# A change to a kernel

A Trainium2 kernel in raw Bass. Each change is traced through the code before it is run; then its result is given, and at the end why.

## The inputs

From the reference program:

~~~python
kernel_name = 'mk_decoder_postln_d1_seqx_r4_b69df2'
~~~

The reference program's inputs, by name, type and shape:

~~~text
x: float32 [4, 1024, 256]
ctx_1024: float32 [4, 77, 256]
L0_attn_Wq: float32 [256, 256]
L0_attn_bq: float32 [256]
L0_attn_Wk: float32 [256, 64]
L0_attn_bk: float32 [64]
L0_attn_Wv: float32 [256, 64]
L0_attn_bv: float32 [64]
L0_attn_Wo: float32 [256, 256]
L0_attn_bo: float32 [256]
L0_xattn_Wq: float32 [256, 256]
L0_xattn_bq: float32 [256]
L0_xattn_Wk: float32 [256, 256]
L0_xattn_bk: float32 [256]
L0_xattn_Wv: float32 [256, 256]
L0_xattn_bv: float32 [256]
L0_xattn_Wo: float32 [256, 256]
L0_xattn_bo: float32 [256]
L0_ffn_w1: float32 [1024, 256]
L0_ffn_b1: float32 [1024]
L0_ffn_w2: float32 [256, 1024]
L0_ffn_b2: float32 [256]
~~~

## The kernel

This version passes the check below. Parts that the changes do not touch are left out, as marked.

~~~python
from contextlib import ExitStack
import concourse.bass as bass
import numpy as np
from concourse import mybir
ALU = mybir.AluOpType
ACT = mybir.ActivationFunctionType
F32 = mybir.dt.float32
BF16 = mybir.dt.bfloat16
AX_X = mybir.AxisListType.X
ROPMAX = bass.bass_isa.ReduceOp.max
P = 128
B, T, D = 4, 1024, 256
NH, NKV, HD = 16, 4, 16
NG = 4
HG = NH // NG
HALF = HD // 2
CT = 77
H = 1024
TH = 512
KC = D // P
NT = TH // P
# ... lines 22 to 30 left out
BLOCKS = 6
ROWS = BLOCKS * HD
VW = 2 * HD
K_PART_OF_BLOCK = (0, 0, 0, 1, 1, 2)
Q_PARTS_OF_RUN = (3, 2, 1)
def program(nc, io, out):
    def dram(name, shape, dt):
        return nc.dram_tensor(name, shape, dt).ap()
    scratch = dict(
        q_parts=dram("q_parts", [B, PARTS, 2, NG, HALF, HG, T], BF16),
        k_rep=dram("k_rep", [B, BLOCKS, 2, NG, HALF, T], BF16),
        v_ones=dram("v_ones", [B, NG, P, T // P, VW], F32),
        xq_parts=dram("xq_parts", [B, PARTS, KC, NG // KC, HD, HG, T], BF16),
        xk_rep=dram("xk_rep", [NG, ROWS, HG, B, CT], BF16),
# ... lines 45 to 64 left out
class Maker:
# ... lines 66 to 68 left out
    def sb(self, name, shape, dt=F32):
        return self.ctx.enter_context(self.nc.sbuf_tensor(f"{self.prefix}_{name}", shape, dt))
    def ps(self, name, shape):
        return self.ctx.enter_context(self.nc.psum_tensor(f"{self.prefix}_{name}", shape, F32))
    def sem(self, name):
        s = self.keep.enter_context(self.nc.semaphore(f"{self.prefix}_{name}"))
        self.sems.append(s)
# ... lines 76 to 88 left out
def project(nc, io, scratch, ident):
    with ExitStack() as ctx:
# ... lines 91 to 98 left out
        q_trig = m.sb("q_trig", [P, 3, T])
# ... lines 100 to 143 left out
        def _(sp):
# ... lines 145 to 185 left out
            def half(b, u, after):
                if after >= 2:
# ... lines 188 to 191 left out
            for blk, part in enumerate(K_PART_OF_BLOCK):
# ... lines 193 to 202 left out
        def _(pe):
            pe.wait_ge(q_w_in, 16)
            with pe.Fori(0, B) as b:
                for u in range(2):
                    pe.wait_ge(x_in[u], b * 16 + 16)
                    pe.wait_ge(q_taken, before(b, u))
                    for a in range(2):
                        for c in range(KC):
                            mm = pe.matmul(q_ps[:, u, a, :], wq[:, c, a, :], xT[:, u, c, :],
                                           start=(c == 0), stop=(c == KC - 1))
                    mm.then_inc(q_done, 1)
                    pe.wait_ge(kv_w_in, 32)
                    pe.wait_ge(k_taken, before(b, u))
                    for a in range(2):
                        for c in range(KC):
                            for s in range(NT):
                                mm = pe.matmul(k_ps[32 * s:32 * s + 32, u, a * P:(a + 1) * P],
                                               wk[:, c, a, :], xT[:, u, c, s * P:(s + 1) * P],
                                               start=(c == 0), stop=(c == KC - 1), tile_position=(0, 32 * s))
                    mm.then_inc(k_done, 1)
                    pe.wait_ge(v_taken, before(b, u))
                    for s in range(NT):
                        for c in range(KC):
                            mm = pe.matmul(v_ps[:, u, s * 64:(s + 1) * 64], xT[:, u, c, s * P:(s + 1) * P],
                                           wv[:, c, :], start=(c == 0), stop=(c == KC - 1))
                    mm.then_inc(v_done, 1)
            pe.wait_ge(ctx_in, 6 * 16)
            pe.wait_ge(q_taken, 2 * B + 2)
            for m_ in range(KC):
                for c in range(KC):
                    mm = pe.matmul(q_ps[:, 0, m_, 0:B * CT], wxk[:, c, m_ * P:(m_ + 1) * P], cT[:, c, :],
                                   start=(c == 0), stop=(c == KC - 1))
            mm.then_inc(xk_mm, 1)
            for b in range(B):
                if b == 2:
                    pe.wait_ge(xv_done, 2)
                for c in range(KC):
                    mm = pe.matmul(q_ps[0:CT, 1, b % 2, 0:D], cT[:, c, b * CT:(b + 1) * CT], wxv[:, c, :],
                                   start=(c == 0), stop=(c == KC - 1))
                mm.then_inc(xv_mm, 1)
        @block.scalar
        def _(act):
            act.wait_ge(trig_in, 5 * 16)
            with act.Fori(0, B) as b:
                for u in range(2):
                    act.wait_ge(stored[u], b * N_STORES + N_STORES)
                    act.wait_ge(q_done, done(b, u))
                    for a in range(2):
                        last = nc.scalar.activation(ab[:, u, a, :], q_ps[:, u, a, :], ACT.Identity,
                                                    bias=q_bias[:, a:a + 1])
                    last.then_inc(q_taken, 1)
                    act.wait_ge(k_done, done(b, u))
                    for a in range(2):
                        last = nc.scalar.activation(kab[:, u, a, :], k_ps[:, u, a * P:(a + 1) * P],
                                                    ACT.Identity, bias=k_bias[:, a:a + 1])
                    last.then_inc(k_taken, 1)
            act.wait_ge(xk_mm, 1)
            for c in range(KC):
                last = nc.scalar.activation(xk[:, c, :], q_ps[:, 0, c, 0:B * CT], ACT.Identity,
                                            bias=xk_bias[:, c:c + 1])
            last.then_inc(xk_taken, 1)
# ... lines 264 to 268 left out
        def _(pool):
# ... lines 270 to 283 left out
                    nc.gpsimd.tensor_tensor(k_rot[:, u, 0], k_by_cs[:, u, 0], k_by_cs[:, u, 1], ALU.subtract)
                    nc.gpsimd.tensor_tensor(k_rot[:, u, 1], k_by_sc[:, u, 0], k_by_sc[:, u, 1],
                                            ALU.subtract).then_inc(k_rot_done, 1)
                    pool.wait_ge(k_rot_done, done(b, u))
                    pool.sem_inc(k_seen, 1)
                    nc.gpsimd.tensor_scalar(k_blk[:, u, 0], k_rot[:, u], 1.0, None, ALU.mult).then_inc(k_p1_done, 1)
                    pool.wait_ge(k_p1_done, done(b, u))
                    nc.gpsimd.tensor_tensor(k_rest[:, u], k_rot[:, u], k_blk[:, u, 0],
                                            ALU.subtract).then_inc(k_rest_done, 1)
                    pool.wait_ge(k_rest_done, done(b, u))
                    pool.sem_inc(k_seen, 1)
                    nc.gpsimd.tensor_scalar(k_blk[:, u, 3], k_rest[:, u], 1.0, None, ALU.mult).then_inc(k_p2_done, 1)
                    pool.wait_ge(k_p2_done, done(b, u))
                    nc.gpsimd.tensor_tensor(k_blk[:, u, 5], k_rest[:, u], k_blk[:, u, 3],
                                            ALU.subtract).then_inc(k_p3_done, 1)
        @block.vector
        def _(dve):
            dve.wait_ge(trig_in, 5 * 16)
            dve.wait_ge(ones_done, 3)
            with dve.Fori(0, B) as b:
                for u in range(2):
                    t = slice(u * TH, (u + 1) * TH)
                    dve.wait_ge(q_taken, done(b, u))
                    nc.vector.tensor_tensor(by_cs[:, u], ab[:, u], q_trig[:, 0:2, t], ALU.mult).then_inc(cs_done, 1)
                    dve.wait_ge(cs_done, done(b, u))
                    nc.vector.tensor_tensor(rot[:, u, 0], by_cs[:, u, 0], by_cs[:, u, 1], ALU.subtract)
                    dve.wait_ge(v_done, done(b, u))
                    nc.vector.tensor_tensor(
                        v_st[:, u, :, :, 0:HD].rearrange("p g k d -> p k g d"),
                        v_ps[:, u, 0:NT * NKV * HD].rearrange("p (k g d) -> p k g d", k=NT, g=NKV),
                        v_bias[:, :].rearrange("p (a g d) -> p a g d", a=1, g=NKV).broadcast_to([P, NT, NKV, HD]),
                        ALU.add).then_inc(v_taken, 1)
                    dve.wait_ge(sc_done, done(b, u))
                    nc.vector.tensor_tensor(rot[:, u, 1], by_sc[:, u, 0], by_sc[:, u, 1],
                                            ALU.subtract).then_inc(rot_done, 1)
                    dve.wait_ge(rot_done, done(b, u))
                    nc.vector.tensor_copy(parts[:, u, 0], rot[:, u]).then_inc(p1_done, 1)
                    dve.wait_ge(p1_done, done(b, u))
                    nc.vector.tensor_tensor(rest[:, u], rot[:, u], parts[:, u, 0], ALU.subtract).then_inc(rest_done, 1)
                    dve.wait_ge(rest_done, done(b, u))
                    nc.vector.tensor_copy(parts[:, u, 1], rest[:, u]).then_inc(p2_done, 1)
                    dve.wait_ge(p2_done, done(b, u))
                    nc.vector.tensor_tensor(parts[:, u, 2], rest[:, u], parts[:, u, 1],
                                            ALU.subtract).then_inc(p3_done, 1)
                    dve.wait_ge(k_p2_done, done(b, u))
                    nc.vector.tensor_copy(k_blk[:, u, 1], k_blk[:, u, 0])
                    nc.vector.tensor_copy(k_blk[:, u, 2], k_blk[:, u, 0])
                    nc.vector.tensor_copy(k_blk[:, u, 4], k_blk[:, u, 3]).then_inc(k_copied, 1)
            dve.wait_ge(ctx_in, 6 * 16)
            dve.wait_ge(xk_p1, 1)
            nc.vector.tensor_tensor(xk_rest[:, :, :], xk[:, :, :], xk_pt[:, 0], ALU.subtract).then_inc(xk_r, 1)
            for b in range(B):
                dve.wait_ge(xv_mm, b + 1)
                nc.vector.tensor_tensor(
                    xv_st[0:CT, b, :, 0:HD], q_ps[0:CT, 1, b % 2, 0:D].rearrange("p (h d) -> p h d", h=NH),
                    xv_bias[0:CT, :].rearrange("p (h d) -> p h d", h=NH), ALU.add).then_inc(xv_done, 1)
            dve.wait_ge(xk_p2, 1)
            nc.vector.tensor_tensor(xk_pt[:, 2], xk_rest[:, :, :], xk_pt[:, 1], ALU.subtract).then_inc(xk_p3, 1)
        running.close()
        with nc.Block() as clearing:
            @clearing.sync
            def _(sp):
                for s in m.sems:
                    sp.sem_clear(s)
def causal_units():
    units = []
    for half in range(2):
        diagonal = range(NT * half, NT * half + NT)
        blocks = diagonal if half == 0 else [kb for pair in zip(range(NT), diagonal) for kb in pair]
        for kb in blocks:
# ... lines 354 to 369 stand in the diff
            group(b, g, NG)
    for g in range(NG):
        group(B - 1, g, NG - 1 - g)
def ahead(b, g, k):
# ... lines 374 to 402 stand in the diff
        k_aug = m.sb("k_aug", [P, NG, T], BF16)
# ... lines 404 to 410 stand in the diff
        u_sb = m.sb("u_sb", [P, 2, TH])
        st_ps = m.ps("st_ps", [P, 2, 2, TH])
        mx_ps = m.ps("mx_ps", [P, NMAX, TH])
        u_ps = m.ps("u_ps", [P, TH])
        loaded = [m.sem(f"loaded{g}") for g in range(NG)]
        guard_in = [m.sem(f"guard_in{g}") for g in range(NG)]
        mask_set = m.sem("mask_set")
        consts_set = m.sem("consts_set")
        max_mm = m.sem("max_mm")
        max_taken = m.sem("max_taken")
        max_seen = m.sem("max_seen")
        exp_seen = m.sem("exp_seen")
        low_max = m.sem("low_max")
        row_max_done = m.sem("row_max_done")
        turned = m.sem("turned")
        guard_high = m.sem("guard_high")
        guard_done = m.sem("guard_done")
        scores_done = m.sem("scores_done")
        exp_done = m.sem("exp_done")
        select_done = m.sem("select_done")
        pv_done = m.sem("pv_done")
        u_taken = m.sem("u_taken")
        u_stored = [m.sem(f"u_stored{h}") for h in range(2)]
        N_LOADS = (3 + 1 + 1) * 16
        block = ctx.enter_context(nc.Block())
        @block.sync
        def _(sp):
            sp.sem_inc(exp_done, 2)
            sp.sem_inc(pv_done, NBUF)
            sp.sem_inc(u_taken, 1)
            for s in u_stored:
                sp.sem_inc(s, 16)
            def load(b, g):
                sp.dma_start(k_aug[0:ROWS, g, :], scratch["k_rep"][bass.ds(b, 1), :, :, g].rearrange(
                    "o k a j t -> (o k a) j t")).then_inc(loaded[g], 16)
                q = scratch["q_parts"][bass.ds(b, 1), :, :, g].rearrange("o s a j h t -> (o s a) j (h t)")
                r0 = 0
                for n in Q_PARTS_OF_RUN:
                    sp.dma_start(q_aug[r0:r0 + n * HD, g].rearrange("r h t -> r (h t)"),
                                 q[0:2 * n]).then_inc(loaded[g], 16)
                    r0 += n * HD
                sp.dma_start(v_aug[:, g].rearrange("p k w -> p (k w)"),
                             scratch["v_ones"][bass.ds(b, 1), g].rearrange("o p k w -> (o p) (k w)")
                             ).then_inc(loaded[g], 16)
            def load_guard(b, g):
                sp.wait_ge(guard_done, b * NG + (g + 1))
                for s in range(2):
                    sp.dma_start(q_aug[ROWS + s:ROWS + s + 1, g].rearrange("s h (c t) -> s (h c) t", t=P),
                                 guard[:, s, :]).then_inc(guard_in[g], 16)
            for g in range(3):
                load(0, g)
            load_guard(0, 0)
            def group(b, g, after):
                if after >= 3:
                    if not (isinstance(b, int) and b == 0 and g == 0):
                        sp.wait_ge(pv_done, b * (NG * NU) + (g * NU + NBUF))
                    load(*ahead(b, g, 3))
                if after >= 1:
                    load_guard(*ahead(b, g, 1))
            run_groups(sp, group)
            for s in u_stored:
                sp.wait_ge(s, 16 * (NGRP + 1))
# ... lines 473 to 509 stand in the diff
                                   q_aug[0:ROWS + 2, g, 2 * x + y, half * TH + q0:half * TH + q0 + w],
                                   start=True, stop=True)
                mm.then_inc(scores_done, 1)
            def values(b, g, u):
                half, kb, q0, w, diag = units[u]
                if u in (0, NT):
                    pe.wait_ge(u_taken, b * (NG * 2) + (g * 2 + half + 1))
                if diag:
                    pe.wait_ge(select_done, b * (NG * NDIAG) + (g * NDIAG + sum(x[4] for x in units[:u]) + 1))
                else:
                    pe.wait_ge(exp_done, b * (NG * 2 * NU) + (g * 2 * NU + 2 * u + 4))
                for h in range(HG):
                    mm = pe.matmul(u_ps[32 * h:32 * h + VW, q0:q0 + w], v_aug[:, g, kb, :],
                                   probs[:, u % NBUF, h, 0:w], start=(u in (0, NT)),
# ... lines 524 to 574 stand in the diff
                nc.vector.tensor_tensor(row_max[:, :, NT:2 * NT], part_max[:, :, NT:2 * NT],
                                        part_max[:, :, 2 * NT:3 * NT], ALU.max).then_inc(row_max_done, 1)
# ... lines 577 to 606 stand in the diff
            def exps(b, g, u):
                half, kb, q0, w, _ = units[u]
                act.wait_ge(pv_done, b * (NG * NU) + (g * NU + u + 1))
                for x in range(2):
                    act.wait_ge(scores_done, b * (NG * 2 * NU) + (g * 2 * NU + 2 * u + x + 1))
                    nc.scalar.activation(probs[:, u % NBUF, 2 * x:2 * x + 2, 0:w], st_ps[:, x, :, 0:w],
                                         ACT.Exp, scale=QK_SCALE).then_inc(exp_done, 1)
            def take(b, g, half):
                act.wait_ge(pv_done, b * (NG * NU) + (g * NU + (NT if half == 0 else NU) + NBUF))
                act.wait_ge(u_stored[half], b * (NG * 16) + (g * 16 + 16))
                nc.scalar.activation(u_sb[:, half, :], u_ps[:, :], ACT.Copy).then_inc(u_taken, 1)
                act.wait_ge(u_taken, b * (NG * 2) + (g * 2 + half + 2))
                act.dma_start(scratch["u_self"][bass.ds(b, 1), half, g].rearrange("o p t -> (o p) t"),
                              u_sb[:, half, :]).then_inc(u_stored[half], 16)
            for u in range(2):
                exps(0, 0, u)
            def group(b, g, after):
                for u in range(NU):
                    if u < NU - 2:
                        exps(b, g, u + 2)
                    elif after:
                        exps(*ahead(b, g, 1), u + 2 - NU)
                    if u == NT - 1:
                        take(b, g, 0)
                take(b, g, 1)
            run_groups(act, group)
        @block.gpsimd
        def _(pool):
            pool.memset(mask[:, :], 0.0).then_inc(mask_set, 1)
            pool.wait_ge(mask_set, 1)
            pool.affine_select(out=mask[:, TH - P:TH], in_=mask[:, TH - P:TH], compare_op=ALU.is_ge,
                               fill=MASKED, base=0, pattern=[[-1, P]], channel_multiplier=1).then_inc(mask_set, 1)
            def group(b, g, after):
                for u, (half, kb, q0, w, diag) in enumerate(units):
                    if diag:
                        pool.wait_ge(exp_done, b * (NG * 2 * NU) + (g * 2 * NU + 2 * u + 4))
                        pool.sem_inc(exp_seen, 1)
                        block_probs = probs[:, u % NBUF, :, 0:P]
                        pool.affine_select(out=block_probs, in_=block_probs, compare_op=ALU.is_ge, fill=0.0,
                                           base=0, pattern=[[0, HG], [1, P]],
                                           channel_multiplier=-1).then_inc(select_done, 1)
            run_groups(pool, group)
def invert(nc, keep, name, u, inv):
    with ExitStack() as ctx:
        m = Maker(nc, ctx, keep, name)
        sums = m.sb("sums", [P, TH])
        recip = m.sb("recip", [P, TH])
        sums_in, recip_done, stored = m.sem("sums_in"), m.sem("recip_done"), m.sem("stored")
        block = ctx.enter_context(nc.Block())
        @block.sync
        def _(sp):
            sp.dma_start(sums[:, :], u.rearrange("b f g (h r) t -> (b f g h) r t", r=VW)[:, HD, :]).then_inc(sums_in, 16)
            sp.wait_ge(recip_done, 1)
            sp.dma_start(inv.rearrange("b f (x d) t -> (b f x) d t", d=HD),
                         recip[:, :].rearrange("p (a t) -> p a t", a=1).broadcast_to([P, HD, TH])).then_inc(stored, 16)
            sp.wait_ge(stored, 16)
        @block.vector
        def _(dve):
            dve.wait_ge(sums_in, 16)
            nc.vector.reciprocal(recip[:, :], sums[:, :]).then_inc(recip_done, 1)
def finish(nc, keep, io, scratch, ident, xmax, cross, out):
    u_dram = scratch["u_cross" if cross else "u_self"]
    inv_dram = scratch["inv_cross" if cross else "inv_self"]
    with ExitStack() as ctx:
        m = Maker(nc, ctx, keep, "fc" if cross else "fs")
        wo = m.sb("wo", [P, KC, D])
        wq = m.sb("wq", [P, KC, KC, P])
        o_bias = m.sb("o_bias", [P, D])
        q_bias = m.sb("q_bias", [P, KC])
        minus_half = m.sb("minus_half", [P, NT])
        unnorm = m.sb("unnorm", [P, 2, KC, TH])
# ... lines 678 to 710 left out
        def _(sp):
# ... lines 712 to 737 left out
            def half(b, u, after):
                if after >= 2:
# ... lines 740 to 750 left out
        def _(pe):
            pe.wait_ge(weights_in, N_WEIGHTS)
            def project_out(b, u):
                pe.wait_ge(attn_done, done(b, u))
                pe.wait_ge(y_done, before(b, u))
                for k in range(NT):
                    for c in range(KC):
                        mm = pe.matmul(o_ps[:, u, k // 2, (k % 2) * D:(k % 2 + 1) * D],
                                       attn[:, u, c, k * P:(k + 1) * P], wo[:, c, :],
                                       start=(c == 0), stop=(c == KC - 1))
                mm.then_inc(o_done, 1)
            project_out(0, 0)
            def half(b, u, after):
                if after:
# ... lines 765 to 767 left out
                for c in range(KC):
                    for k in range(NT):
                        mm = pe.transpose(t_ps[:, c, k * P:(k + 1) * P], xn[:, u, k, c * P:(c + 1) * P],
                                          ident[:, :])
                mm.then_inc(t_done, 1)
                if not cross:
                    pe.wait_ge(xnT_done, done(b, u))
                    pe.wait_ge(q_taken, b * 2 + (u + 2))
                    for m_ in range(KC):
                        for c in range(KC):
                            mm = pe.matmul(q_ps[:, m_, :], wq[:, c, m_, :], xnT[:, u, c, :],
                                           start=(c == 0), stop=(c == KC - 1))
                    mm.then_inc(q_done, 1)
            run_halves(pe, half)
        @block.scalar
        def _(act):
            act.wait_ge(weights_in, N_WEIGHTS)
            def half(b, u, after):
# ... lines 786 to 798 left out
                for c in range(KC):
                    last = nc.scalar.activation(q[:, u, c, :], q_ps[:, c, :], ACT.Identity,
                                                bias=q_bias[:, c:c + 1])
                last.then_inc(q_taken, 1)
            run_halves(act, half)
        @block.gpsimd
        def _(pool):
# ... lines 806 to 808 left out
            def prepare(b, u):
# ... lines 810 to 813 left out
                nc.gpsimd.tensor_tensor(res_b[:, u], res[:, u],
                                        o_bias[:, :].rearrange("p (a d) -> p a d", a=1).broadcast_to([P, NT, D]),
                                        ALU.add).then_inc(biased, 1)
            prepare(0, 0)
            prepare(0, 1)
            def half(b, u, after):
# ... lines 820 to 822 left out
                if after >= 2:
# ... lines 824 to 826 left out
        def _(dve):
            def add_residual(b, u):
# ... lines 829 to 831 left out
                nc.vector.tensor_tensor(y[:, u], o_ps[:, u].rearrange("p k (a d) -> p (k a) d", a=2),
                                        res_b[:, u], ALU.add).then_inc(y_done, 1)
            add_residual(0, 0)
            def half(b, u, after):
                dve.wait_ge(y_done, done(b, u))
                for k in range(NT):
                    last = nc.vector.bn_stats(stats[:, u, k, :], y[:, u, k, :])
                last.then_inc(stats_done, 1)
                dve.wait_ge(stats_done, done(b, u))
                dve.sem_inc(stats_seen, 1)
                for k in range(NT):
                    last = nc.vector.bn_aggr(mv[:, u, k, :], stats[:, u, k, :])
                last.then_inc(mv_done, 1)
                dve.wait_ge(mv_done, done(b, u))
                nc.vector.tensor_scalar(var_eps[:, u, :], mv[:, u, :, 1], EPS, None, ALU.add).then_inc(var_done, 1)
                dve.wait_ge(rstd_done, done(b, u))
                dve.wait_ge(stored[u], b * N_STORES + N_STORES)
                for k in range(NT):
                    last = nc.vector.tensor_scalar(xn[:, u, k, :], y[:, u, k, :], mv[:, u, k, 0:1],
                                                   rstd[:, u, k:k + 1], ALU.subtract, ALU.mult)
                last.then_inc(xn_done, 1)
                if after:
                    add_residual(*later(b, u, 1))
                if cross:
                    dve.wait_ge(xn_done, done(b, u))
                    nc.vector.tensor_reduce(xmax[:, bass.ds((b * 2 + u) * NT, NT)], xn[:, u], AX_X,
# ... lines 858 to 869 left out
def cross_attend(nc, keep, scratch, ident):
    NMAX = 2
    NCH = T // P
    with ExitStack() as ctx:
        m = Maker(nc, ctx, keep, "ca")
        q_aug = m.sb("q_aug", [P, NG, HG, T], BF16)
        k_aug = m.sb("k_aug", [P, NG, HG, P], BF16)
        v_aug = m.sb("v_aug", [P, NG, HG, VW])
        probs = m.sb("probs", [P, 2, HG, TH])
        row_max = m.sb("row_max", [P, 2, HG, NCH])
        guard = m.sb("guard", [HG * NCH, 2, 2, P], BF16)
        u_sb = m.sb("u_sb", [P, 2, 2, TH])
        st_ps = m.ps("st_ps", [P, 2, 2, TH])
        mx_ps = m.ps("mx_ps", [P, NMAX, HG, P])
# ... lines 884 to 888 left out
        max_mm = m.sem("max_mm")
        max_taken = m.sem("max_taken")
        turned = m.sem("turned")
        guard_high = m.sem("guard_high")
        guard_done = m.sem("guard_done")
        scores_done = m.sem("scores_done")
        exp_done = m.sem("exp_done")
# ... lines 896 to 901 left out
        def _(sp):
            sp.sem_inc(exp_done, 2)
# ... lines 904 to 908 left out
            def load(b, g):
                sp.dma_start(k_aug[0:ROWS, g, :, 0:CT],
# ... lines 911 to 914 left out
                for n in Q_PARTS_OF_RUN:
                    sp.dma_start(q_aug[r0:r0 + n * HD, g].rearrange("r h t -> r (h t)"),
                                 q[0:n]).then_inc(loaded[g], 16)
                    r0 += n * HD
                sp.dma_start(v_aug[0:CT, g], scratch["xv_ones"][bass.ds(b, 1), :, g * HG:(g + 1) * HG, :].rearrange(
                    "o t h w -> (o t) h w")).then_inc(loaded[g], 16)
            def load_guard(b, g):
                sp.wait_ge(guard_done, b * NG + (g + 1))
                for s in range(2):
                    sp.dma_start(q_aug[ROWS + s:ROWS + s + 1, g].rearrange("s h (c t) -> s (h c) t", t=P),
# ... lines 925 to 933 left out
            def group(b, g, after):
                if after >= 3:
                    if not (isinstance(b, int) and b == 0 and g == 0):
                        sp.wait_ge(pv_done, b * (NG * 2) + (g * 2 + 2))
                    load(*ahead(b, g, 3))
                if after >= 2:
                    load_guard(*ahead(b, g, 2))
# ... lines 941 to 945 left out
        def _(pe):
            pe.wait_ge(pads_set, 1)
            def max_task(b, g, c):
                first = isinstance(b, int) and b == 0 and g == 0
                if c == 0:
                    pe.wait_ge(loaded[g], b * N_LOADS + N_LOADS)
                if c >= NMAX or not first:
                    pe.wait_ge(max_taken, b * (NG * NCH) + (g * NCH + c - NMAX + 1))
                for h in range(HG):
                    mm = pe.matmul(mx_ps[:, c % NMAX, h, 0:CT], q_aug[0:ROWS, g, h, c * P:(c + 1) * P],
                                   k_aug[0:ROWS, g, h, 0:CT], start=True, stop=True)
                mm.then_inc(max_mm, 1)
            def turn_max(b, g):
                pe.wait_ge(max_taken, b * (NG * NCH) + (g * NCH + NCH))
                if not (isinstance(b, int) and b == 0 and g == 0):
                    pe.wait_ge(guard_done, b * NG + g)
                pe.transpose(turn_ps[0:HG * NCH, 0:P], row_max[:, g % 2].rearrange("p h c -> p (h c)"),
                             ident[:, :]).then_inc(turned, 1)
            def scores(b, g, half):
                if half == 0:
                    pe.wait_ge(guard_in[g], b * 32 + 32)
                for x in range(2):
                    pe.wait_ge(exp_done, b * (NG * 4) + (g * 4 + 2 * half + x + 1))
                    for y in range(2):
                        mm = pe.matmul(st_ps[:, x, y, :], k_aug[0:ROWS + 2, g, 2 * x + y, :],
                                       q_aug[0:ROWS + 2, g, 2 * x + y, half * TH:(half + 1) * TH],
                                       start=True, stop=True)
                    mm.then_inc(scores_done, 1)
            def values(b, g, half):
                pe.wait_ge(u_taken[1 - half], b * NG + (g + 1))
                pe.wait_ge(exp_done, b * (NG * 4) + (g * 4 + 2 * half + 4))
                for h in range(HG):
                    mm = pe.matmul(u_ps[32 * h:32 * h + VW, :], v_aug[:, g, h, :], probs[:, half, h, :],
                                   start=True, stop=True, tile_position=(0, 32 * h), skip_group_check=True)
                mm.then_inc(pv_done, 1)
            for g in range(2):
                for c in range(NCH):
                    max_task(0, g, c)
                turn_max(0, g)
            scores(0, 0, 0)
            def group(b, g, after):
                def maxima(c0, c1):
                    if after >= 2:
                        for c in range(c0, c1):
                            max_task(*ahead(b, g, 2), c)
                maxima(0, 2)
                scores(b, g, 1)
                maxima(2, 4)
                values(b, g, 0)
                if after:
                    scores(*ahead(b, g, 1), 0)
# ... lines 997 to 999 left out
                if after >= 2:
                    turn_max(*ahead(b, g, 2))
            run_groups(pe, group)
        @block.vector
        def _(dve):
            dve.memset(v_aug[:, :, :, :], 0.0)
            dve.memset(k_aug[0:ROWS, :, :, :], 0.0)
            dve.memset(k_aug[ROWS:ROWS + 2, :, :, CT:P], 0.0)
            dve.memset(k_aug[ROWS:ROWS + 2, :, :, 0:CT], -1.0).then_inc(pads_set, 1)
            def maxima(b, g, c0, c1):
                for c in range(c0, c1):
                    dve.wait_ge(max_mm, b * (NG * NCH) + (g * NCH + c + 1))
                    nc.vector.tensor_reduce(row_max[:, g % 2, :, c], mx_ps[:, c % NMAX, :, 0:CT], AX_X,
                                            ALU.max).then_inc(max_taken, 1)
            def split(b, g):
                dve.wait_ge(turned, b * NG + (g + 1))
                nc.vector.tensor_copy(guard[:, g % 2, 0, :], turn_ps[0:HG * NCH, 0:P]).then_inc(guard_high, 1)
                dve.wait_ge(guard_high, b * NG + (g + 1))
                nc.vector.tensor_tensor(guard[:, g % 2, 1, :], turn_ps[0:HG * NCH, 0:P], guard[:, g % 2, 0, :],
                                        ALU.subtract).then_inc(guard_done, 1)
# ... lines 1020 to 1026 left out
            def group(b, g, after):
                if after >= 2:
                    maxima(*ahead(b, g, 2), 0, 6)
                take_second(b, g)
                if after >= 2:
                    maxima(*ahead(b, g, 2), 6, NCH)
                    split(*ahead(b, g, 2))
            run_groups(dve, group)
        @block.scalar
        def _(act):
            def exps(b, g, half):
                act.wait_ge(pv_done, b * (NG * 2) + (g * 2 + half + 1))
                for x in range(2):
                    act.wait_ge(scores_done, b * (NG * 4) + (g * 4 + 2 * half + x + 1))
                    nc.scalar.activation(probs[:, half, 2 * x:2 * x + 2, :], st_ps[:, x, :, :],
                                         ACT.Exp, scale=QK_SCALE).then_inc(exp_done, 1)
# ... lines 1043 to 1047 left out
            def group(b, g, after):
                exps(b, g, 1)
                take_first(b, g)
                if after:
                    exps(*ahead(b, g, 1), 0)
            run_groups(act, group)
def ffn(nc, keep, io, scratch, xmax, out):
    NCHUNK = 2 * B
    with ExitStack() as ctx:
# ... lines 1057 to 1060 left out
        b2 = m.sb("b2", [P, D])
# ... lines 1062 to 1116 left out
        def _(sp):
# ... lines 1118 to 1126 left out
            sp.dma_start(b2[:, :], io["b2"].rearrange("(a n) -> a n", a=1).broadcast_to([P, D])).then_inc(b_in, 16)
# ... lines 1128 to 1152 left out
        def _(pe):
            pe.wait_ge(w_q, 2)
            with pe.Fori(0, NCHUNK // 2) as j:
                for u in range(2):
                    i = j * 2 + u
                    pe.wait_ge(x_q, i + 3)
                    for h in range(HC):
                        pe.wait_ge(gelu_done, i * HC + (h + 1))
                        for c in range(KC):
                            mm = pe.matmul(ps[:, h, :], w1q[:, c, h * P:(h + 1) * P], xTq[:, u, c, :],
                                           start=(c == 0), stop=(c == KC - 1))
                        mm.then_inc(mm1, 1)
            pe.wait_ge(gelu_done, NCHUNK * HC + HC)
            with pe.Fori(0, NCHUNK // 2) as j:
                for u in range(2):
                    i = j * 2 + u
                    pe.wait_ge(y_done, i + 1)
                    for s in range(2):
                        pe.wait_ge(h_q, i * 2 + (s + 1))
                        for k in range(NT):
                            for c in range(HC // 2):
                                cc = s * (HC // 2) + c
                                mm = pe.matmul(ps[:, 4 * u + k, 0:D], hq[:, s, c, k * P:(k + 1) * P],
                                               w2q[:, cc, :], start=(cc == 0), stop=(cc == HC - 1),
                                               skip_group_check=True)
                        mm.then_inc(mm2, 1)
        @block.scalar
        def _(act):
# ... lines 1181 to 1205 left out
        def _(pool):
# ... lines 1207 to 1214 left out
            nc.gpsimd.tensor_scalar(b2s[:, :], b2[:, :], s2[:, 0:1], None, ALU.mult).then_inc(consts, 1)
            pool.wait_ge(consts, 3)
            with pool.Fori(0, NCHUNK // 2) as j:
                for u in range(2):
                    i = j * 2 + u
                    pool.wait_ge(res_in[u], j * 16 + 16)
                    nc.gpsimd.tensor_tensor(res[:, u], res[:, u],
                                            b2s[:, :].rearrange("p (a d) -> p a d", a=1).broadcast_to([P, NT, D]),
                                            ALU.add).then_inc(res_b, 1)
# ... lines 1224 to 1227 left out
        def _(dve):
            nc.vector.tensor_reduce(tmax[:, 0:1], xmax[:, :], AX_X, ALU.max).then_inc(wmax, 1)
            dve.wait_ge(w_in[0], 16)
            nc.vector.tensor_reduce(tmax[:, 1:2], w1_flat, AX_X, ALU.max, apply_absolute_value=True).then_inc(wmax, 1)
            dve.wait_ge(w_in[1], 16)
            nc.vector.tensor_reduce(tmax[:, 2:3], w2_flat, AX_X, ALU.max, apply_absolute_value=True).then_inc(wmax, 1)
# ... lines 1234 to 1248 left out
            with dve.Fori(0, NCHUNK // 2) as j:
                for u in range(2):
                    i = j * 2 + u
                    dve.wait_ge(x_in[u], j * 16 + 16)
                    nc.vector.tensor_scalar(xT[:, u], xT[:, u], inv[:, 0:1], MAGIC, ALU.mult,
                                            ALU.add).then_inc(x_round, 1)
# ... lines 1255 to 1257 left out
                    for a in range(HC // 2):
                        dve.wait_ge(gelu_done, i * HC + (2 * a + 2 + HC))
                        nc.vector.tensor_reduce(hmax[:, bass.ds(i * (HC // 2) + a, 1)],
                                                h_all[:, bass.ds(i, 1), 2 * a:2 * a + 2, :].rearrange(
                                                    "p o a t -> p (o a t)"), AX_X,
                                                ALU.max, apply_absolute_value=True).then_inc(hmax_done, 1)
            dve.wait_ge(hmax_done, NCHUNK * HC // 2 + 2)
            nc.vector.tensor_reduce(tmax[:, 3:4], hmax[:, :], AX_X, ALU.max).then_inc(wmax, 1)
# ... lines 1266 to 1270 left out
            with dve.Fori(0, NCHUNK // 2) as j:
                for u in range(2):
# ... lines 1273 to 1282 left out
                    nc.vector.scalar_tensor_tensor(y[:, :, :], ps[:, 4 * u:4 * u + NT, 0:D], s2[:, 0:1],
                                                   res[:, u], ALU.mult, ALU.add).then_inc(y_done, 1)
                    dve.wait_ge(y_done, i + 3)
                    for k in range(NT):
                        last = nc.vector.bn_stats(stats[:, k, :], y[:, k, :])
                    last.then_inc(st_done, 1)
                    dve.wait_ge(st_done, i + 1)
                    dve.sem_inc(st_seen, 1)
                    for k in range(NT):
                        last = nc.vector.bn_aggr(mv[:, k, :], stats[:, k, :])
                    last.then_inc(mv_done, 1)
                    dve.wait_ge(mv_done, i + 1)
                    nc.vector.tensor_scalar(var_eps[:, :], mv[:, :, 1], EPS, None, ALU.add).then_inc(var_done, 1)
                    dve.wait_ge(rstd_done, i + 1)
                    for k in range(NT):
                        last = nc.vector.tensor_scalar(res[:, u, k, :], y[:, k, :], mv[:, k, 0:1],
                                                       rstd[:, k:k + 1], ALU.subtract, ALU.mult)
                    last.then_inc(out_done, 1)
def layouts(inputs):
# ... lines 1302 to 1304 left out
    g, j, h = np.meshgrid(np.arange(NG), np.arange(HALF), np.arange(HG), indexing="ij")
    head = (g * HG + h).ravel() * HD
# ... lines 1307 to 1309 left out
    g, d, h = np.meshgrid(np.arange(NG), np.arange(HD), np.arange(HG), indexing="ij")
    x_cols = ((g * HG + h) * HD + d).ravel()
    i = inputs
    x = i["x"].reshape(B * T, D)
    a = {
        "x": c(x), "xT": c(x.T), "cT": c(i["ctx_1024"].reshape(B * CT, D).T),
        "wq": c(i["L0_attn_Wq"][:, q_cols]), "wk": c(i["L0_attn_Wk"][:, k_cols]), "wv": c(i["L0_attn_Wv"]),
        "q_bias": c(i["L0_attn_bq"][q_cols].T), "k_bias": c(np.tile(i["L0_attn_bk"][k_cols].T, (NT, 1))),
        "bv": c(i["L0_attn_bv"]), "swo": c(i["L0_attn_Wo"]), "sbo": c(i["L0_attn_bo"]),
        "xwq": c(i["L0_xattn_Wq"].T[:, x_cols]), "xq_bias": c(i["L0_xattn_bq"][x_cols].reshape(KC, P).T),
        "wxk": c(i["L0_xattn_Wk"].T[:, x_cols]), "xk_bias": c(i["L0_xattn_bk"][x_cols].reshape(KC, P).T),
        "wxv": c(i["L0_xattn_Wv"].T), "bxv": c(i["L0_xattn_bv"]),
        "xwo": c(i["L0_xattn_Wo"].T), "xbo": c(i["L0_xattn_bo"]),
        "w1T": c(i["L0_ffn_w1"].T), "b1": c(i["L0_ffn_b1"].reshape(HC, P).T), "w2T": c(i["L0_ffn_w2"].T), "b2": c(i["L0_ffn_b2"]),
    }
    inv_freq = (1.0 / 10000.0 ** (np.arange(0, HD, 2, dtype=np.float32) / HD)).astype(np.float32)
    freqs = np.arange(T, dtype=np.float32)[:, None] * inv_freq[None, :]
    cos, sin = np.cos(freqs).astype(np.float32), np.sin(freqs).astype(np.float32)
    trig = np.stack([cos, sin, cos])
    q_pair = (np.arange(P) // HG) % HALF
# ... lines 1330 to 1335 left out
def kernel(**inputs):
# ... lines 1337 to 1342 left out
    out = nc.dram_tensor("out", (B * T, D), F32, kind="ExternalOutput").ap()
    program(nc, io, out)
    r = run_bass_kernel_spmd(nc, [{f"in_{n}": a for n, a in arrays.items()}], core_ids=[0])
    return r.results[0]["out"].reshape(B, T, D)
~~~

## The check

Each version is built for the chip and then run in the instruction-level simulator with its race detector on. The run must end, and the outputs must be finite and agree with the reference within bounds. A version can fail by a data race, a semaphore race, a deadlock, NaN or inf, wrong values, a read of memory that it has not written, or a refusal by the build. The simulator fills memory that was never written with NaN and refuses most reads of bytes that still belong to an earlier tile.

## Change 1, to the kernel above

~~~diff
--- before.py
+++ after.py
@@ -354,16 +354,18 @@
             first = max(0, kb - NT * half)
             units.append((half, kb, first * P, TH - first * P, kb in diagonal))
     return units
-def max_tasks():
-    tasks = []
+def max_fills():
+    fills = []
     for h in range(HG):
-        for c in range(T // P):
-            if c < NT:
-                tasks.append((h, c, 0, P * (c + 1), True, c))
-            else:
-                tasks.append((h, c, 0, TH, False, c))
-                tasks.append((h, c, TH, P * (c - NT + 1), True, c + NT))
-    return tasks
+        fills += [[(h, c, 0, TH, False, c, 0)] for c in range(NT, 2 * NT)]
+        for half in range(2):
+            k0, col = half * TH, half * NT
+            fills.append([(h, half * NT + 3, k0, 4 * P, True, col * 2 + 3, 0)])
+            fills.append([(h, half * NT + 2, k0, 3 * P, True, col * 2 + 2, 0),
+                          (h, half * NT, k0, P, True, col * 2, 3 * P)])
+        fills.append([(h, half * NT + 1, half * TH, 2 * P, True, half * NT * 2 + 1, half * 2 * P)
+                      for half in range(2)])
+    return fills
 def run_groups(eng, group):
     with eng.Fori(0, B - 1) as b:
         for g in range(NG):
@@ -374,29 +376,26 @@
     return b + (g + k) // NG, (g + k) % NG
 def self_attend(nc, keep, scratch, ident):
     units = causal_units()
-    tasks = max_tasks()
-    NU, NTASK = len(units), len(tasks)
+    fills = max_fills()
+    NU, NF = len(units), len(fills)
     NDIAG = sum(x[4] for x in units)
     NBUF, NMAX = 3, 3
     LATE = 7
-    SLOT_SHARE = (2, 2, 3)
-    cost = [x[3] + 96 for x in tasks]
-    share = [sum(cost[:t + 1]) / sum(cost) for t in range(NTASK)]
+    SLOT_SHARE = (1, 1, 1)
     slot_work = [part * (x[3] + 64) for x in units for part in SLOT_SHARE]
     slot_end = [sum(slot_work[:k + 1]) / sum(slot_work) for k in range(3 * NU)]
     head_start = 1 - slot_end[3 * LATE - 1]
-    EARLY = sum(s <= head_start for s in share)
-    TURN_AFTER = NMAX
-    assert EARLY > TURN_AFTER
-    order = [("max", t) for t in range(NTASK)]
-    order.insert(TURN_AFTER, ("turn", 0))
-    bank = {item: k % NMAX for k, item in enumerate(order)}
+    EARLY = int(NF * head_start)
     by_slot = [[] for _ in range(3 * NU)]
-    for t in range(NTASK):
-        ahead_by = 2 if t < EARLY else 1
-        at = share[t] - head_start if ahead_by == 1 else share[t] + slot_end[3 * LATE - 1]
+    for f in range(NF):
+        ahead_by = 2 if f < EARLY else 1
+        at = (f + 1) / NF + (-head_start if ahead_by == 1 else slot_end[3 * LATE - 1])
         slot = min([k for k in range(3 * NU) if slot_end[k] >= at - 1e-9] + [3 * NU - 1])
-        by_slot[max(slot, 3 * LATE) if ahead_by == 2 else min(slot, 3 * LATE - 1)].append((ahead_by, t))
+        by_slot[max(slot, 3 * LATE) if ahead_by == 2 else min(slot, 3 * LATE - 1)].append((ahead_by, f))
+    TURN_UNIT = LATE + 2
+    TURN_AFTER = sum(len(by_slot[3 * LATE + x]) for x in range(2))
+    turn_place = (1, 1, slice(units[TURN_UNIT][3], units[TURN_UNIT][3] + P))
+    assert units[TURN_UNIT][3] + P <= TH and TURN_AFTER < EARLY
     with ExitStack() as ctx:
         m = Maker(nc, ctx, keep, "sa")
         q_aug = m.sb("q_aug", [P, NG, HG, T], BF16)
@@ -404,7 +403,7 @@
         v_aug = m.sb("v_aug", [P, NG, T // P, VW])
         probs = m.sb("probs", [P, NBUF, HG, TH])
         mask = m.sb("mask", [P, TH])
-        unused = m.sb("unused", [P, sum(x[3] for x in tasks if x[4])], BF16)
+        unused = m.sb("unused", [P, sum(x[3] for f in fills for x in f if x[4])], BF16)
         part_max = m.sb("part_max", [P, HG, T // P + NT])
         row_max = m.sb("row_max", [P, HG, T // P])
         guard = m.sb("guard", [HG * T // P, 2, P], BF16)
@@ -473,37 +472,27 @@
         @block.tensor
         def _(pe):
             pe.wait_ge(consts_set, 1)
-            def max_task(b, g, t):
-                h, c, k0, w, _, _ = tasks[t]
+            def fill_max(b, g, f):
                 first = isinstance(b, int) and b == 0 and g == 0
-                if t == 0:
+                if f == 0:
                     pe.wait_ge(loaded[g], b * N_LOADS + N_LOADS)
-                mine = bank["max", t]
-                earlier = [it for it in order[:order.index(("max", t))] if bank[it] == mine]
-                if first:
-                    earlier = [it for it in earlier if it[0] == "max"]
-                if earlier and earlier[-1][0] == "turn":
-                    pe.wait_ge(guard_done, b * NG + g)
-                elif earlier:
-                    pe.wait_ge(max_taken, b * (NG * NTASK) + (g * NTASK + earlier[-1][1] + 1))
-                elif not first:
-                    last = [it for it in order if bank[it] == mine][-1]
-                    pe.wait_ge(max_taken, b * (NG * NTASK) + ((g - 1) * NTASK + last[1] + 1))
-                pe.matmul(mx_ps[:, mine, 0:w], q_aug[0:ROWS, g, h, c * P:(c + 1) * P],
-                          k_aug[0:ROWS, g, k0:k0 + w], start=True, stop=True).then_inc(max_mm, 1)
+                if f >= NMAX or not first:
+                    pe.wait_ge(max_taken, b * (NG * NF) + (g * NF + f - NMAX + 1))
+                for h, c, k0, w, _, _, at in fills[f]:
+                    mm = pe.matmul(mx_ps[:, f % NMAX, at:at + w], q_aug[0:ROWS, g, h, c * P:(c + 1) * P],
+                                   k_aug[0:ROWS, g, k0:k0 + w], start=True, stop=True)
+                mm.then_inc(max_mm, 1)
             def turn_max(b, g):
                 pe.wait_ge(row_max_done, b * NG + (g + 1))
-                mine = bank["turn", 0]
-                held = [it for it in order[:TURN_AFTER] if bank[it] == mine][-1]
-                b2, g2 = ahead(b, g, 1)
-                if not (isinstance(b2, int) and b2 >= B):
-                    pe.wait_ge(max_taken, b2 * (NG * NTASK) + (g2 * NTASK + held[1] + 1))
-                pe.transpose(mx_ps[0:HG * T // P, mine, 0:P], row_max[:, :, :].rearrange("p h c -> p (h c)"),
+                x, y, cols = turn_place
+                pe.transpose(st_ps[0:HG * T // P, x, y, cols], row_max[:, :, :].rearrange("p h c -> p (h c)"),
                              ident[:, :]).then_inc(turned, 1)
-            def scores(b, g, u, x):
+            def scores(b, g, u, x, after=0):
                 half, kb, q0, w, _ = units[u]
                 if u == 0 and x == 0:
                     pe.wait_ge(guard_in[g], b * 32 + 32)
+                if u == TURN_UNIT + 1 and x == turn_place[0] and after:
+                    pe.wait_ge(guard_done, b * NG + (g + 2))
                 pe.wait_ge(exp_done, b * (NG * 2 * NU) + (g * 2 * NU + 2 * u + x + 1))
                 for y in range(2):
                     mm = pe.matmul(st_ps[:, x, y, 0:w], k_aug[0:ROWS + 2, g, kb * P:(kb + 1) * P],
@@ -524,51 +513,51 @@
                                    stop=(u in (NT - 1, NU - 1)), tile_position=(0, 32 * h),
                                    skip_group_check=True)
                 mm.then_inc(pv_done, 1)
-            for t in range(NTASK):
-                max_task(0, 0, t)
-            for t in range(EARLY):
-                if t == TURN_AFTER:
+            for f in range(NF):
+                fill_max(0, 0, f)
+            for f in range(EARLY):
+                if f == NMAX:
                     turn_max(0, 0)
-                max_task(0, 1, t)
+                fill_max(0, 1, f)
             for u in range(2):
                 for x in range(2):
                     scores(0, 0, u, x)
             def group(b, g, after):
                 for u in range(NU):
-                    if u == LATE and after == 1:
-                        turn_max(*ahead(b, g, 1))
                     for x in range(3):
                         if x == 2:
                             values(b, g, u)
                         elif u < NU - 2:
-                            scores(b, g, u + 2, x)
+                            scores(b, g, u + 2, x, after)
+                            if u == LATE and x == turn_place[0] and after:
+                                turn_max(*ahead(b, g, 1))
                         elif after:
                             scores(*ahead(b, g, 1), u + 2 - NU, x)
-                        for k, t in by_slot[3 * u + x]:
-                            if k == 2 and t == TURN_AFTER and after >= 2:
-                                turn_max(*ahead(b, g, 1))
+                        for k, f in by_slot[3 * u + x]:
                             if after >= k:
-                                max_task(*ahead(b, g, k), t)
+                                fill_max(*ahead(b, g, k), f)
             run_groups(pe, group)
         @block.vector
         def _(dve):
             dve.memset(k_aug[ROWS:ROWS + 2, :, :], -1.0).then_inc(consts_set, 1)
             dve.wait_ge(mask_set, 2)
-            def maximum(b, g, t):
-                h, c, k0, w, diag, col = tasks[t]
-                off = sum(x[3] for x in tasks[:t] if x[4])
-                dve.wait_ge(max_mm, b * (NG * NTASK) + (g * NTASK + t + 1))
-                scores_in = mx_ps[:, bank["max", t], 0:w]
-                if diag:
+            widths = [x[3] if x[4] else 0 for f in fills for x in f]
+            def maximum(b, g, f):
+                dve.wait_ge(max_mm, b * (NG * NF) + (g * NF + f + 1))
+                if fills[f][0][4]:
                     dve.sem_inc(max_seen, 1)
-                    nc.vector.tensor_tensor_reduce(
-                        unused[:, off:off + w], scores_in, mask[:, TH - w:TH], 1.0, -3.0e38,
-                        ALU.add, ALU.max, part_max[:, h, col:col + 1]).then_inc(max_taken, 1)
-                else:
-                    nc.vector.tensor_reduce(part_max[:, h, col:col + 1], scores_in,
-                                            AX_X, ALU.max).then_inc(max_taken, 1)
+                for k, (h, c, k0, w, diag, col, at) in enumerate(fills[f]):
+                    scores_in = mx_ps[:, f % NMAX, at:at + w]
+                    if diag:
+                        off = sum(widths[:sum(len(x) for x in fills[:f]) + k])
+                        last = nc.vector.tensor_tensor_reduce(
+                            unused[:, off:off + w], scores_in, mask[:, TH - w:TH], 1.0, -3.0e38,
+                            ALU.add, ALU.max, part_max[:, h, col:col + 1])
+                    else:
+                        last = nc.vector.tensor_reduce(part_max[:, h, col:col + 1], scores_in, AX_X, ALU.max)
+                last.then_inc(max_taken, 1)
             def combine(b, g):
-                dve.wait_ge(max_taken, b * (NG * NTASK) + (g * NTASK + NTASK))
+                dve.wait_ge(max_taken, b * (NG * NF) + (g * NF + NF))
                 if not (isinstance(b, int) and b == 0 and g == 0):
                     dve.wait_ge(turned, b * NG + g)
                 nc.vector.tensor_copy(row_max[:, :, 0:NT], part_max[:, :, 0:NT]).then_inc(low_max, 1)
@@ -577,30 +566,31 @@
                 dve.wait_ge(row_max_done, b * NG + (g + 1))
             def split(b, g):
                 dve.wait_ge(turned, b * NG + (g + 1))
-                turned_max = mx_ps[0:HG * T // P, bank["turn", 0], 0:P]
+                x, y, cols = turn_place
+                turned_max = st_ps[0:HG * T // P, x, y, cols]
                 nc.vector.tensor_copy(guard[:, 0, :], turned_max).then_inc(guard_high, 1)
                 dve.wait_ge(guard_high, b * NG + (g + 1))
                 nc.vector.tensor_tensor(guard[:, 1, :], turned_max, guard[:, 0, :],
                                         ALU.subtract).then_inc(guard_done, 1)
-            for t in range(NTASK):
-                maximum(0, 0, t)
+            for f in range(NF):
+                maximum(0, 0, f)
             combine(0, 0)
-            for t in range(EARLY):
-                if t == TURN_AFTER:
+            for f in range(EARLY):
+                if f == NMAX:
                     split(0, 0)
-                maximum(0, 1, t)
+                maximum(0, 1, f)
             def group(b, g, after):
                 if after >= 1:
-                    for t in range(EARLY, NTASK):
-                        maximum(*ahead(b, g, 1), t)
+                    for f in range(EARLY, NF):
+                        maximum(*ahead(b, g, 1), f)
                     combine(*ahead(b, g, 1))
                 if after == 1:
                     split(*ahead(b, g, 1))
                 if after >= 2:
-                    for t in range(EARLY):
-                        if t == TURN_AFTER:
+                    for f in range(EARLY):
+                        if f == TURN_AFTER:
                             split(*ahead(b, g, 1))
-                        maximum(*ahead(b, g, 2), t)
+                        maximum(*ahead(b, g, 2), f)
             run_groups(dve, group)
         @block.scalar
         def _(act):
~~~

### Trace

1. Hunks in order.
- `max_fills` replaces `max_tasks`: 9 fills per head, NF = 36; several matmuls share one `mx_ps` bank at offsets `at`.
- Planning: `SLOT_SHARE = (1, 1, 1)`, new `EARLY`, `by_slot`, `TURN_UNIT = 9`, `TURN_AFTER`, `turn_place` inside `st_ps[:, 1, 1]`.
- `unused` is sized from the fills.
- PE: `fill_max` uses bank `f % NMAX`; `turn_max` writes `st_ps` and loses its `max_taken` wait; `scores` gains a `guard_done` wait.
- PE schedule: prologue turn at `f == NMAX`; in the loop, turn after `scores(b, g, 9, 1)`.
- DVE: `maximum` loops over a fill, one `max_taken` per fill; `combine` counts NF.
- `split` reads `st_ps`; loops run over fills.

2. Constants. Unit widths are 512, 384, 256, 128 for half 0. Half 1 has kb 0,4,1,5,2,6,3,7, widths 512, 512, 512, 384, 512, 256, 512, 128. NU = 12. Widths plus 64 sum to 5376, so slot work totals 16128. Units 0 to 6 sum to 3264, so `slot_end[20]` = 0.6071 and `head_start` = 0.3929. `EARLY` = int(14.14) = 14. `units[9][3]` = 256, so `cols` = 256:384 and 384 ≤ 512. Slot 21 ends at 0.6349 and slot 22 at 0.6627. Fill 0 has `at` = 0.6349, which is exactly 10240/16128: slot 21. Fill 1 has 0.66270 = 10688/16128: slot 22. `TURN_AFTER` = 2 < 14, so the assert holds.

3. Are the `part_max` columns right? Non-diagonal fills write col c = 4..7. With `col = half * NT`, half 0 writes 3, 2, 0 and half 1 writes 11, 10, 8. The last fill writes 1 and 9. The old code wrote c for c < 4 and c + 4 for c ≥ 4, the same set with the same `k0` and widths. All 12 columns are written per head. Packed widths are 384 + 128 and 256 + 256, each exactly one 512-column bank. The Trainium skill, "PSUM — Partial Sum Buffer", states that a starting matmul clears written-bits, not data; each packed matmul has `start=True, stop=True`, so the earlier result stays readable. `off` gives each diagonal piece its own range of `unused`.

4. Is the `mx_ps` rotation safe? Global fill n = 36·G + f uses bank f % 3, and 36 divides by 3. The wait `max_taken >= n - 2` means fill n − 3 has been taken. For G = 1, f = 0 this is 34, i.e. fill 33 of group 0, bank 0. The increment sits on the fill's last DVE instruction. Fills are issued in ascending order: group g issues 14..35 of g+1, then 0..13 of g+2. The rotation closes.

5. Can PE and DVE block each other in the prologue? PE at f = 3 waits `row_max_done >= 1`, which needs only the 36 fills of group 0. DVE at f = 3 waits `turned >= 1`, raised at that point. No cycle forms.

6. Does the prologue turn collide with the first scores? `turn_max(0, 0)` writes `st_ps[0:32, 1, 1, 256:384]` and `split(0, 0)` reads it. `scores(0, 0, 0, 0)` waits `guard_in[0] >= 32`, and those DMAs follow `sp.wait_ge(guard_done, 1)`. That increment sits on the last read in `split`. Scores of unit 0, x = 1, overwrite the region only after that chain.

7. Loop turn, deadlock question. At u = 7, x = 1, PE waits `row_max_done >= G + 2`. All ahead-1 fills were issued in slots ≤ 20. Fill 0 of g+2 precedes the turn (slot 21); fill 1 follows it (slot 22, issued after `turn_max`). DVE takes fills 0 and 1 and then runs `split`, which waits `turned`. PE's `guard_done >= G + 2` wait stands in `scores(.., 10, 1)` at u = 8, x = 1, after slot 22. Fill 2 has `at` = 0.6905 = `slot_end[23]`. Fill 3 (0.7183, slot 24, ending 0.7262) needs fill 0 taken. No wait precedes its source. With `after == 1`, `split` follows `combine` directly; with `after == 0` there is no turn and no guard wait.

8. Does the turn overwrite unread scores? `scores(b, g, 9, 1)` waits `exp_done >= base + 20`. With the preset of 2, that is 18 real increments: unit 8, x = 1 has been read. The transpose follows in PE program order and writes columns 256:384, which unit 9 (width 256) leaves free. Unit 10 writes 0:512 only after `guard_done`. The previous `split` read is ordered before this transpose by the same wait one group earlier. Byte-level hazards close here.

9. Who else uses that bank? `st_ps` is `[P, 2, 2, TH]` fp32, so each (x, y) is one 2 KiB bank. `scores(b, g, 9, 1)` ends with `mm.then_inc(scores_done, 1)` on the matmul into bank (1, 1). ScalarE waits only `pv_done` and `scores_done`, then reads `st_ps[:, x, :, 0:w]` with x = 1, w = 256: banks (1, 0) and (1, 1), all 128 partitions. The next PE instruction is `pe.transpose(st_ps[0:HG * T // P, x, y, cols], ...)`: bank (1, 1), partitions 0 to 31. Its only wait is `row_max_done`. No wait on `exp_done` separates it from that activation, and ScalarE never waits on `turned`. TensorE's write and ScalarE's read of one bank and quadrant are therefore unordered.

10. The second pair. `split` waits `turned` and `guard_high` and reads `st_ps[0:32, 1, 1, 256:384]` twice on VectorE. The activation of unit 9, x = 1 is ordered with neither read: ScalarE's waits do not include `guard_done`, and DVE's do not include `exp_done`. The same skill page states that two engines on one bank and 32-partition quadrant collide even at disjoint columns, reads against reads included, with wrong data and an error status. In the old code the turn had a rotation bank of `mx_ps` guarded by `max_taken` and `guard_done`; that bank-wide exclusivity is gone. The first occurrence is group (0, 0), u = 7, where `after` is nonzero. The Trainium skill does not say at what granularity the simulator's race detector tracks PSUM; the check's list names a bank conflict as a data race.

11. Remaining places. The transpose output is fp32, 32 partitions by 128 columns, legal in PSUM. It clears the bank's written-bits on quadrant 0, harmless since scores use `start=True`. `row_max` reuse stays guarded by `dve.wait_ge(turned, b * NG + g)` in `combine`. `guard` rewrite: `split` for G+1 follows `turned`, which follows PE's `guard_in[g]` wait at `scores` of unit 0 for group G, so the earlier guard DMAs have finished. Two consecutive reductions in a fill write different `part_max` columns and `unused` ranges, with `max_seen` raised once ahead of them. PSUM use is unchanged.

12. Weighing. Values, counts and progress close in steps 2 to 8 and 11. The open fault is steps 9 and 10: bank (1, 1), quadrant 0 of `st_ps` is touched by TensorE's transpose and VectorE's reads with no ordering against ScalarE's activation of unit 9, x = 1, in every group that has a successor. The lack of order holds on every schedule, and the transpose issues directly behind the matmul that releases the activation. A pass remains possible if only overlapping bytes are compared, since the columns are disjoint. The forecast is a PSUM bank conflict.

Verdict before the run: it fails with a data race (chance of passing: 33 in 100).

### Result

The version failed with a data race.

~~~text
PsumBankConflict: PSUM bank conflict (core 0): PE WRITE(sa_st_ps) and the earlier Activation READ(sa_st_ps) both use PSUM bank 3, partitions 0-31, and nothing orders them: the earlier instruction is Activation instruction #58 and engine PE is only synchronized with Activation instructions through #56.
Prior Instruction I-4467 : ACT Activation wait:S[sa_scores_done]>=R[Activation_tmp_4464] out=[dt.float32@sa_probs_set+1024:[[6144, 128], [512, 2], [1, 256]]] in=[dt.float32@sa_st_ps_set+1024:[[2048, 128], [512, 2], [1, 256]], 0, 0.25, 0] func=ActivationFunctionType.Exp  update:S[sa_exp_done]++1
Current Instruction I-1119 :  PE Matmult wait:S[sa_row_max_done]>=R[PE_tmp_1116] out=[dt.float32@sa_st_ps_set+1792:[[2048, 32], [1, 128]]] in=[dt.float32@ident_set:[[128, 128], [1, 128]], dt.float32@sa_row_max_set:[[32, 128], [1, 32]]] start_tensor_calc=True stop_tensor_calc=True is_transpose=True tile_size=(128, 32) tile_position=(0, 0)  update:S[sa_turned]++1
~~~

## Trying a fix

Steps 9 and 10 found it: Activation #58 is the width-256 Exp of unit 9, x = 1, while PE knows only #56, unit 8, when the transpose enters PSUM bank 3. The turn needs a wait for #58, which also orders the reads in `split`.

~~~diff
--- before.py
+++ after.py
@@ -531,4 +531,5 @@
                             scores(b, g, u + 2, x, after)
                             if u == LATE and x == turn_place[0] and after:
+                                pe.wait_ge(exp_done, b * (NG * 2 * NU) + (g * 2 * NU + 2 * TURN_UNIT + x + 3))
                                 turn_max(*ahead(b, g, 1))
                         elif after:
~~~

The added count is base + 22: preset 2 plus 20 activations, the last being unit 9, x = 1. VectorE follows through `turned`, and unit 10, x = 1 already waits `guard_done`. The new deadlock risk looks closed: that activation needs `scores` of unit 9 and `values` through unit 6, all issued before. A hidden second fault in the packed fills remains the main doubt, a small one beside the closed ordering. Chance of passing: 87 in 100.

The patched version passed the check.

The pass confirms that the added `exp_done` wait closes the reported conflict and does not deadlock; the patched version was not run on a chip. It cures the fault: TensorE now follows the Exp, and VectorE follows TensorE through `turned`. It gives up the overlap of the turn, and of the TensorE work behind it, with that Exp. The packed fills and the new schedule stay.

## Why change 1 failed

The deciding rule comes from the Trainium skill, "PSUM — Partial Sum Buffer": two engines on one bank and 32-partition quadrant collide even at disjoint columns. In the original kernel the turn used an `mx_ps` bank guarded by `max_taken` and `guard_done`, and the `exp_done` waits in `scores` ordered TensorE with ScalarE on `st_ps`.

On a chip an overlap in time would raise the collision error and corrupt reads (not run).

The trace in hindsight. Step 9 decided it: it named the transpose, the Exp of unit 9 with x = 1, bank (1, 1) and partitions 0 to 31. One clause of step 10 is false: the printed list of the check names a data race but no bank conflict, and only the result shows that a bank conflict counts as one. The result settles the doubt of steps 10 and 12: the detector also reports accesses to disjoint columns of one bank and quadrant. Step 10's second pair, `split` against the same Exp, is not reported, and the patched version orders it through `turned`. The message does not name the group, so step 10's group (0, 0) remains likely only.

To carry over. When a change parks a result in the free columns of a PSUM bank that another engine reads or writes, check that semaphore waits, direct or through a third engine, order the accesses of different engines to that bank and quadrant; disjoint columns do not separate them.
